# A change to a kernel

A Trainium2 kernel in raw Bass. Each change is traced through the code before it is run; then its result is given, and at the end why.

## The inputs

From the reference program:

~~~python
kernel_name = 'mk_gnn_preln_d4_gnn_r32_cd4fd2'
~~~

The reference program's inputs, by name, type and shape:

~~~text
x: float32 [3125, 64]
src: int32 [53125]
dst: int32 [53125]
edge_attr_64: float32 [53125, 64]
edge_weight: float32 [53125]
L1_gnn_W: float32 [64, 64]
L1_gnn_b: float32 [64]
L2_gnn_W_self: float32 [64, 64]
L2_gnn_W_neigh: float32 [64, 64]
L3_gnn_msg_W1: float32 [192, 128]
L3_gnn_msg_b1: float32 [128]
L3_gnn_msg_W2: float32 [128, 64]
L3_gnn_msg_b2: float32 [64]
L3_gnn_node_W1: float32 [128, 128]
L3_gnn_node_b1: float32 [128]
L3_gnn_node_W2: float32 [128, 64]
L3_gnn_node_b2: float32 [64]
L3_gnn_ln_scale: float32 [64]
L3_gnn_ln_offset: float32 [64]
~~~

## The kernel

This version passes the check below. Parts that the changes do not touch are left out, as marked.

~~~python
from contextlib import ExitStack
import concourse.bass as bass
from concourse import mybir
F32 = mybir.dt.float32
F16 = mybir.dt.float16
BF16 = mybir.dt.bfloat16
I32 = mybir.dt.int32
ALU = mybir.AluOpType
ACT = mybir.ActivationFunctionType
AX = mybir.AxisListType
N = 3125
E = 53125
D = 64
HID = 128
P = 128
NC = -(-N // P)
NPAD = NC * P
LASTN = N - (NC - 1) * P
T = -(-E // P)
# ... lines 20 to 29 left out
assert T == G * Q * IT
WIDE = -(-N // 16) * 16
LAST_ROWS = WIDE - (NC - 1) * P
PAIRS = T // 2
PW = 20
PC = NC * PW
# ... lines 36 to 42 stand in the diff
NO_KEY = 512
GW = 64
GROUPS = T // G
EARLY = 3 * 4 * P + 12
# ... lines 47 to 53 stand in the diff
PASS_DEG, PASS_L0, PASS_L1, PASS_L2, PASS_L3 = 0, 1, 4, 5, 6
NPASS = 7
def general_path(nc, sem, base_row, x, src, dst, edge_attr, edge_weight, w1, b1, w2s, w2n, mw1, mb1, mw2, mb2,
                 nw1, nb1, nw2, nb2, ln_scale, ln_offset, out):
    with ExitStack() as ctx:
        def sb(name, shape, dt=F32):
            return ctx.enter_context(nc.sbuf_tensor(name, shape, dt))
# ... lines 61 to 63 left out
        raw_dst = sb("general_raw_dst", [P, 4, P], I32)
        raw_src = sb("general_raw_src", [P, 4, P], I32)
# ... lines 66 to 69 left out
        src_i = sb("general_src_i", [P, 4 * P], I32)
        wcol = sb("general_wcol", [P, 4 * P])
        ident = sb("general_ident", [P, P])
        iota_i = sb("general_iota_i", [P, P], I32)
        iota_row = sb("general_iota_row", [P, P])
        iota_ip = sb("general_iota_ip", [P, 1], I32)
        iota_p = sb("general_iota_p", [P, 1])
# ... lines 77 to 98 left out
        cur = sb("general_cur", [GP, NC, D])
# ... lines 100 to 104 left out
        deg = sb("general_deg", [GP, NC, 2])
# ... lines 106 to 125 left out
        seg = ctx.enter_context(nc.psum_tensor("general_seg", [P, 4, 512], F32))
# ... lines 127 to 134 left out
        seg_done = [sem(f"seg_done{q}") for q in range(Q)]
# ... lines 136 to 141 left out
        hid_done = [sem(f"hid_done{r}") for r in range(2)]
        hid_ready = [sem(f"hid_ready{r}") for r in range(2)]
        msg_done = [sem(f"msg_done{r}") for r in range(2)]
        msg_ready = [sem(f"msg_ready{r}") for r in range(2)]
        acc_step = sem("acc_step")
        dve_chain = sem("dve_chain")
# ... lines 148 to 153 left out
        ev = sem
        def on_sync(sp):
# ... lines 156 to 176 left out
            for k in range(6):
                sp.wait_ge(table_ready, k + 1)
                sp.dma_start(table.rearrange("(p c) d -> p c d", c=NC), cur[:, :, :]).then_inc(table_stored, 16)
# ... lines 180 to 183 left out
            def l3_loads(it, q, base, edges):
                sp.wait_ge(seg_done[q], 1 + PASS_L3 * IT + it)
                if edges == G * P:
                    sp.dma_start(X[:, q, :, D:2 * D],
                                 edge_attr[bass.ds(base * P, G * P), :].rearrange("(j e) d -> e j d", e=P)).then_inc(edges_loaded[q], 16)
                else:
                    whole = edges // P
                    sp.dma_start(X[:, q, 0:whole, D:2 * D],
                                 edge_attr[base * P:(base + whole) * P, :].rearrange("(j e) d -> e j d", e=P)).then_inc(tail_loaded, 16)
                    sp.wait_ge(tail_loaded, 16)
                    sp.dma_start(X[0:edges - whole * P, q, whole, D:2 * D],
                                 edge_attr[(base + whole) * P:E, :]).then_inc(edges_loaded[q], 16)
                sp.dma_start(drel_bc[:, q, :], drel_flat[bass.ds(base * P, G * P)].partition_broadcast(P)).then_inc(drel_loaded[q], 16)
# ... lines 197 to 199 left out
                for j in range(G):
                    sp.dma_start(prw[:, q, j, :], pr_table[bass.ds(nodes[j], W), :]).then_inc(prw_loaded[q], 16)
# ... lines 202 to 209 left out
        def on_gpsimd(pool):
# ... lines 211 to 214 left out
            pool.iota(iota_i[:, :], [[1, P]], base=0, channel_multiplier=0).then_inc(pool_chain, 1)
            pool.iota(iota_ip[:, :], [[1, 1]], base=0, channel_multiplier=1).then_inc(pool_chain, 1)
            pool.wait_ge(pool_chain, 3)
            pool.affine_select(out=ident[:, :], in_=ident[:, :], compare_op=ALU.not_equal, fill=1.0,
                               base=0, pattern=[[-1, P]], channel_multiplier=1).then_inc(fills, 1)
            pool.tensor_copy(iota_row[:, :], iota_i[:, :]).then_inc(fills, 1)
            pool.tensor_copy(iota_p[:, :], iota_ip[:, :]).then_inc(fills, 1)
# ... lines 222 to 228 left out
            def gathers(g):
                pool.wait_ge(table_stored, 16 * (g + 1))
                with pool.Fori(0, IT) as it:
                    for q in range(Q):
                        pool.wait_ge(idx_ready[q], g * IT + it + 1)
                        pool.wait_ge(seg_done[q], 1 + (g + 1) * IT + it)
                        pool.sem_inc(gathers_begun, 1)
                        for j in range(G):
                            pool.indirect_dma_start(
                                out=X[:, q, j, 0:D], out_offset=None, in_=table,
                                in_offset=bass.IndirectOffsetOnAxis(ap=idx[:, q, j:j + 1], axis=0)).then_inc(gathered[q], 16)
# ... lines 240 to 252 left out
        def evacuate_h(act, layer):
            for k in range(ROUNDS):
                chunks = min(4, NC - 4 * k)
                act.wait_ge(ev(f"h_ps_{layer}"), k + 1)
                nc.scalar.copy(h_t[:, 4 * k:4 * k + chunks, :],
                               seg[0:D, k % 4, 0:chunks * GP].rearrange("d (c p) -> d c p", p=GP)).then_inc(ev(f"h_t_{layer}"), 1)
# ... lines 259 to 315 left out
        def on_tensor(pe):
# ... lines 317 to 404 left out
            with pe.Fori(0, IT) as it:
                for s in range(Q + 3):
# ... lines 407 to 427 left out
                    if 2 <= s <= Q + 1:
# ... lines 429 to 437 left out
                        op.then_inc(msg_done[r], 1)
                    if s >= 3:
# ... lines 440 to 447 left out
                        op.then_inc(seg_done[q], 1)
# ... lines 449 to 464 left out
        def on_vector(dve):
            dve.sem_inc(acc_step, Q * G)
            links = [0]
            pows = [0]
            def link(op):
                links[0] += 1
                op.then_inc(dve_chain, 1)
                dve.wait_ge(dve_chain, links[0])
# ... lines 473 to 493 left out
            def edge_pass(n, weighted=False, acc=acc_t, rows=D, l3=False):
                with dve.Fori(0, IT) as it:
                    for q in range(Q):
                        base = it * (Q * G) + q * G
                        dve.wait_ge(seg_done[q], 1 + n * IT + it)
# ... lines 499 to 506 left out
                        if l3:
                            dve.wait_ge(drel_loaded[q], (it + 1) * 16)
                            dve.tensor_scalar(onehot_t[:, q, :], drel_bc[:, q, :], iota_p[:, 0:1], None, ALU.is_equal).then_inc(onehot_t_ready[q], 1)
                    for q in range(Q):
                        base = it * (Q * G) + q * G
# ... lines 512 to 515 left out
                        dve.wait_ge(seg_done[q], 1 + n * IT + it + 1)
                        for j in range(G):
                            dve.wait_ge(acc_step, Q * G + n * T + base + j)
                            window = acc[:, bass.ds(nodes[j], W)]
                            dve.tensor_tensor(window, window, seg[0:rows, bank, j * W:(j + 1) * W], ALU.add).then_inc(acc_step, 1)
            dve.wait_ge(ld_edges, 9 * 16)
            dve.tensor_copy(src_t[:, :, :], raw_src[:, :, :]).then_inc(ev("src_t_ready"), 1)
            dve.tensor_tensor(drel_t[:, :, :], raw_dst[:, :, :], raw_dst[:, :, 0:1].broadcast_to([P, 4, P]), ALU.subtract).then_inc(ev("drel_t_ready"), 1)
# ... lines 524 to 555 left out
            for g in range(3):
                clear_acc()
                dve.sem_inc(table_ready, 1)
# ... lines 559 to 570 left out
            dve.sem_inc(table_ready, 1)
# ... lines 572 to 574 left out
            dve.tensor_tensor(cur[:, :, :], cur[:, :, :], big_nodes, ALU.add).then_inc(ev("conv1_in"), 1)
            for k in range(ROUNDS):
                chunks = min(4, NC - 4 * k)
                dve.wait_ge(ev("conv1_ps"), k + 1)
                dve.tensor_copy(h_t[:, 4 * k:4 * k + chunks, :],
                                seg[0:D, k % 4, 0:chunks * GP].rearrange("d (c p) -> d c p", p=GP)).then_inc(ev("conv1_t"), 1)
# ... lines 581 to 587 left out
            dve.sem_inc(table_ready, 1)
            dve.sem_inc(ev("h_L2"), 1)
# ... lines 590 to 601 left out
            dve.sem_inc(table_ready, 1)
            dve.sem_inc(ev("h_L3"), 1)
# ... lines 604 to 612 left out
def dense_path(nc, sem, base_row, pair_row, x, src, dst, edge_attr, edge_weight, w1, b1, w2s, w2n, mw1, mb1, mw2, mb2,
               nw1, nb1, nw2, nb2, ln_scale, ln_offset, out):
    with ExitStack() as ctx:
        def sb(name, shape, dt=F32):
            return ctx.enter_context(nc.sbuf_tensor(name, shape, dt))
# ... lines 618 to 621 left out
        A = sb("A", [P, NC, AW], F16)
        a_words = A[:, :, :].rearrange("p s d -> p (s d)").bitcast(F32)
        carved = {"prep": 0, "l3": 0}
        def carve(phase, n):
            at = carved[phase]
            carved[phase] = at + n
            assert at + n <= NC * AW // 2
            return a_words[:, at:at + n]
        raw_dst, raw_src, raw_w = (carve("prep", 4 * P) for _ in range(3))
        group_base, pair_base, next_base = (carve("prep", 4).bitcast(I32) for _ in range(3))
        assert carved["prep"] <= EARLY
        raw_dst, raw_src = raw_dst.bitcast(I32), raw_src.bitcast(I32)
        src_lo, src_hi = (carve("prep", 4 * P).bitcast(I32) for _ in range(2))
        drel_t, src_t, dst_t, key_r_t, key_l_t, key_b_t, key_rest = (carve("prep", 4 * P) for _ in range(7))
        below = carve("prep", 4 * THR)
        starts = carve("prep", THR)
        group_base_f = carve("prep", 4)
        w2_cat = carve("prep", 2 * D)[0:D, :]
# ... lines 640 to 646 stand in the diff
        iota_r = sb("iota_r", [P, PC], F16)
        chunk_start = sb("chunk_start", [P, NC])
        ones = sb("ones", [P, 1])
# ... lines 650 to 654 left out
        cur = sb("cur", [P, NC, D])
        pair = sb("pair", [P, NC * 2 * D])
        acc_mem = sb("acc_mem", [P, (8 * PC + 2 * 8 * P + 4 * TK) // 2])
# ... lines 658 to 661 left out
        deg = sb("deg", [P, NC, 4])
# ... lines 663 to 666 left out
        idx = sb("idx", [P, Q, G], I32)
        key_r, dst_c = (pair[:, k * TK:(k + 1) * TK] for k in range(2))
        small = pair[:, 2 * TK:NC * D].bitcast(F16)
# ... lines 670 to 677 stand in the diff
        onehot1 = pair[:, Q * G * D:Q * G * (D + GW)].rearrange("p (q j w) -> p q j w", q=Q, j=G)
        turn1 = pair[0:D, Q * G * (D + GW):Q * G * (D + GW) + 2 * 4 * P].rearrange("p (r e) -> p r e", r=2)
        h_nb = pair[:, :].rearrange("p (c d) -> p c d", d=2 * D)
        nb = h_nb[:, :, 0:D]
        hs = h_nb[:, :, D:2 * D]
        acc_h = acc_mem[:, :].bitcast(F16)
        hot_l_at = 8 * PC
        w_parts_at = hot_l_at + 2 * 8 * P
        hot_r = acc_h[:, 0:hot_l_at].rearrange("p (t c) -> p t c", t=8)
        hot_l = acc_h[:, hot_l_at:w_parts_at].rearrange("p (h v k) -> p h v k", h=2, k=8)
        w_parts = acc_mem[:, :].bitcast(BF16)[:, w_parts_at:w_parts_at + 4 * TK].rearrange("p (t v) -> p t v", v=4)
        half = NC * 2 * D
        x_parts = [m.bitcast(F16)[:, 0:half].rearrange("p (s k d) -> p s k d", k=2, d=D)
                   for m in (acc_mem[:, 0:half // 2], pair[:, 0:half // 2])]
        sums_t = acc_mem[:, half // 2:half // 2 + 2 * 4 * P].rearrange("p (r e) -> p r e", r=2)
        squared, roots, roots_step = (acc_mem[:, half // 2 + 2 * 4 * P + 2 * NC * i:half // 2 + 2 * 4 * P + 2 * NC * (i + 1)].rearrange("p (k c) -> p k c", k=2)
# ... lines 694 to 700 stand in the diff
        onehot_t = carve("l3", Q * G * P)[0:GW, :].rearrange("p (q e) -> p q e", q=Q)
        drel_bc = carve("l3", Q * G * P)[0:GW, :].rearrange("p (q e) -> p q e", q=Q)
        prw = carve("l3", Q * HID)[0:GW, :].rearrange("p (q h) -> p q h", q=Q)
# ... lines 704 to 723 left out
        turn2_ring = acc_mem[:, 0:2 * 4 * P].rearrange("p (r e) -> p r e", r=2)
        scratch = a_words[:, NC * AW // 2 - NC * D:NC * AW // 2].rearrange("p (c d) -> p c d", d=D)
        big = ctx.enter_context(nc.psum_tensor("big", [P, 4, 512], F32))
        seg = ctx.enter_context(nc.psum_tensor("seg", [P, 4, 512], F32))
        big_nodes = big[:, :, :].rearrange("p a b -> p (a b)")[:, 0:NC * D].rearrange("p (c d) -> p c d", d=D)
        banks = [big[:, b, :] for b in range(4)] + [seg[:, b, :] for b in range(4)]
        ld_edges, ld_x, ld_w, ld_l3 = sem("dense_ld_edges"), sem("dense_ld_x"), sem("dense_ld_w"), sem("ld_l3")
        fills = sem("dense_fills")
        pads = sem("dense_pads")
# ... lines 733 to 740 stand in the diff
        onehot_ready = [sem(f"onehot_ready{q}") for q in range(Q)]
        seg_done = [sem(f"seg_done{q}") for q in range(Q)]
        edges_loaded = [sem(f"edges_loaded{q}") for q in range(Q)]
# ... lines 744 to 748 left out
        hid_done = [sem(f"hid_done{r}") for r in range(2)]
        hid_ready = [sem(f"hid_ready{r}") for r in range(2)]
        msg_done = [sem(f"msg_done{r}") for r in range(2)]
        msg_ready = [sem(f"msg_ready{r}") for r in range(2)]
        acc_step = sem("acc_step")
        dve_chain = sem("dve_chain")
# ... lines 755 to 758 left out
        ev = sem
# ... lines 760 to 763 left out
        def load_nodes(eng, row, at, n, top):
            _, v = nc.values_load_multi_w_load_instructions(
                row[0:1, bass.ds(at, n)], engines=[eng.engine], min_val=0, max_val=top,
                skip_runtime_bounds_check_because="node or tile numbers, bounded where they were made")
            return v
# ... lines 769 to 773 left out
        def load_edges(sp):
# ... lines 775 to 777 left out
            for c in range(4):
                groups = min(P // G, GROUPS - c * P // G)
# ... lines 780 to 794 left out
        def load_bases(act):
# ... lines 796 to 807 left out
            nc.scalar.copy(st_d[:, 0:1], ones[:, :]).then_inc(fills, 1)
        def on_sync(sp):
# ... lines 810 to 815 left out
            for k, cols in enumerate(HALVES):
                sp.wait_ge(table_ready, k + 1)
                sp.dma_start(table_nodes[:, cols, :], cur[:, cols, :]).then_inc(table_stored, 16)
# ... lines 819 to 835 left out
            def l3_loads(it, q, base, edges):
                sp.wait_ge(hid_done[q % 2], 1 + 2 * it + q // 2)
                if edges == G * P:
                    sp.dma_start(X[:, q, :, D:2 * D],
                                 edge_attr[bass.ds(base * P, G * P), :].rearrange("(j e) d -> e j d", e=P)).then_inc(edges_loaded[q], 16)
                else:
                    whole = edges // P
                    sp.dma_start(X[:, q, 0:whole, D:2 * D],
                                 edge_attr[base * P:(base + whole) * P, :].rearrange("(j e) d -> e j d", e=P)).then_inc(tail_loaded, 16)
                    sp.wait_ge(tail_loaded, 16)
                    sp.dma_start(X[0:edges - whole * P, q, whole, D:2 * D],
                                 edge_attr[(base + whole) * P:E, :]).then_inc(edges_loaded[q], 16)
                sp.dma_start(drel_bc[:, q, :], drel_flat[bass.ds(base * P, G * P)].partition_broadcast(GW)).then_inc(drel_loaded[q], 16)
                node = load_nodes(sp, base_row, base, 1, N - 1)[0]
                sp.dma_start(prw[:, q, :], pr_table[bass.ds(node, GW), :]).then_inc(prw_loaded[q], 16)
# ... lines 851 to 861 left out
        def pad_edges(pool):
# ... lines 863 to 868 left out
            pool.memset(xs[:, NC - 1, :], 0.0).then_inc(ev("x_padded"), 1)
            pool.memset(ident[:, :], 0.0).then_inc(ev("ident_cleared"), 1)
            pool.wait_ge(ev("ident_cleared"), 1)
# ... lines 872 to 878 stand in the diff
            pool.memset(ones[:, :], 1.0).then_inc(fills, 1)
            pool.memset(hot_l[:, 1, :, :], 0.0).then_inc(fills, 1)
        def on_gpsimd(pool):
            pool_links = [0]
            def pool_link(op):
                pool_links[0] += 1
                op.then_inc(pool_chain, 1)
                pool.wait_ge(pool_chain, pool_links[0])
            def gathers(g, rows, slot_free):
                pool.wait_ge(table_stored, 32 * (g + 1))
                with pool.Fori(0, IT) as it:
                    for q in range(Q):
                        pool.wait_ge(idx_ready[q], g * IT + it + 1)
                        slot_free(it, q)
                        pool.sem_inc(gathers_begun, 1)
                        for j in range(G):
                            pool.indirect_dma_start(
                                out=rows[:, q, j, 0:D], out_offset=None, in_=table,
                                in_offset=bass.IndirectOffsetOnAxis(ap=idx[:, q, j:j + 1], axis=0)).then_inc(gathered[q], 16)
            def rows_summed(it, q):
                pool.wait_ge(seg_done[q], 1 + it)
# ... lines 900 to 902 left out
            pool_link(pool.tensor_copy(group_base_f, group_base))
            pool.wait_ge(ev("dst_t_ready"), 1)
            pool.tensor_tensor(drel_t.rearrange("p (c e) -> p c e", e=P), dst_t.rearrange("p (c e) -> p c e", e=P),
                               group_base_f.rearrange("p (c a) -> p c a", a=1).broadcast_to([P, 4, P]),
                               ALU.subtract).then_inc(ev("drel_t_ready"), 1)
            pool.memset(w_parts[:, T:TK, :], 0.0)
            pool.memset(w_parts[:, 0:T, 0], 1.0)
            pool.wait_ge(ev("mean0_ready"), 1)
            pool.tensor_tensor(total, xs[:, :, :], per_node(st_c), ALU.subtract).then_inc(ev("centred0"), 1)
# ... lines 912 to 917 left out
            pool_link(pool.tensor_copy(w_parts[:, 0:T, 1], wcol[:, 0:T]))
            pool_link(pool.tensor_tensor(w_res, wcol[:, 0:T], w_parts[:, 0:T, 1], ALU.subtract))
            pool_link(pool.tensor_copy(w_parts[:, 0:T, 2], w_res))
            pool_link(pool.tensor_tensor(w_res, w_res, w_parts[:, 0:T, 2], ALU.subtract))
# ... lines 922 to 932 stand in the diff
            gathers(0, rows1, rows_summed)
            gathers(1, X, rows_transposed)
        def steps(eng, stages):
            longest = max(lag for lag, _ in stages)
            peeled = -(-longest // Q)
            def one_step(it, s, first, last):
                for lag, f in stages:
                    if first <= s - lag < last:
# ... lines 941 to 943 left out
            with eng.Fori(peeled, IT) as it:
# ... lines 945 to 948 left out
        def copy_idx(it, q):
            nc.scalar.copy(idx[:, q, :], src_i[:, bass.ds(it * (Q * G) + q * G, G)]).then_inc(idx_ready[q], 1)
        def on_scalar(act):
            for free in x_t_ready + hid_ready + msg_ready:
                act.sem_inc(free, 1)
            act.sem_inc(window_kept, 4)
            act.wait_ge(ld_edges, 13 * 16)
            nc.scalar.copy(dst_t, raw_dst).then_inc(ev("dst_t_ready"), 1)
            act.wait_ge(ev("src_lo_ready"), 1)
            nc.scalar.copy(key_l_t, src_lo).then_inc(ev("key_l_t_ready"), 1)
            nc.scalar.copy(src_t, raw_src).then_inc(ev("src_t_ready"), 1)
            for n, b, t in ((5, 4, drel[:, :]), (6, 6, wcol[:, :])):
                act.wait_ge(ev("cols_ps"), n)
                nc.scalar.copy(t, banks[b][:, 0:TK]).then_inc(ev("edge_cols"), 1)
            act.wait_ge(ev("w2_ps"), 1)
            nc.scalar.copy(w2_t[:, :], banks[7][:, 0:D]).then_inc(ev("edge_cols"), 1)
# ... lines 965 to 977 stand in the diff
                for k in range(ROUNDS):
                    cols = min(4 * P, WIDE - 4 * k * P)
                    act.wait_ge(ev("sums_ps"), n * ROUNDS + k + 1)
                    if n * ROUNDS + k >= 2:
                        act.wait_ge(ev("sums_nodes"), n * ROUNDS + k - 1)
                    nc.scalar.copy(sums_t[:, k % 2, 0:cols], seg[:, 2 + k % 2, 0:cols]).then_inc(ev("sums_t"), 1)
# ... lines 984 to 988 left out
            for k in range(ROUNDS):
# ... lines 990 to 993 left out
                nc.scalar.copy(turn1[:, k % 2, 0:n], seg[0:D, k % 2, 0:n]).then_inc(ev("conv1_t"), 1)
            with act.Fori(1, IT) as it:
                for q in range(Q):
                    act.wait_ge(seg_done[q], 1 + it)
                    copy_idx(it, q)
            for q in range(Q):
                act.wait_ge(seg_done[q], 1 + IT)
                copy_idx(0, q)
            copy_sums(3)
            for k in range(ROUNDS):
# ... lines 1004 to 1007 left out
                nc.scalar.copy(turn2_ring[:, k % 2, 0:n], seg[:, k % 2, 0:n]).then_inc(ev("h_t_L2"), 1)
            for k in range(ROUNDS):
                n = min(4, NC - 4 * k) * P
                act.wait_ge(ev("h_ps_L3"), k + 1)
                nc.scalar.copy(h_t[:, 4 * k * P:4 * k * P + n], seg[D:2 * D, k % 4, 0:n]).then_inc(ev("h_t_L3"), 1)
# ... lines 1013 to 1018 left out
            act.sem_inc(ev("pr_ready"), 1)
# ... lines 1020 to 1025 left out
            def copy_rows(it, q):
                r, k = q % 2, it * 2 + q // 2
                act.wait_ge(transposed[r], k + 3)
                act.wait_ge(hid_done[r], k + 2)
                nc.scalar.copy(x_t[:, r, :], big[:, r, :]).then_inc(x_t_ready[r], 1)
            def hidden(it, q):
                r, k = q % 2, it * 2 + q // 2
                act.wait_ge(hid_done[r], k + 3)
                act.wait_ge(msg_done[r], k + 1)
                nc.scalar.activation(hid_t[:, r, :], big[:, 2 + r, :], ACT.Relu, bias=mb1_sb).then_inc(hid_ready[r], 1)
            def message(it, q):
                r, k = q % 2, it * 2 + q // 2
                act.wait_ge(msg_done[r], k + 2)
                if q >= 2:
                    act.wait_ge(seg_done[q - 2], 2 + IT + it)
                else:
                    act.wait_ge(seg_done[q + 2], 1 + IT + it)
                nc.scalar.activation(msg[:, r, :, :], seg[:, 2 + r, 0:G * D].rearrange("p (j d) -> p j d", d=D),
                                     ACT.Relu).then_inc(msg_ready[r], 1)
            steps(act, [(0, next_idx), (3, copy_rows), (4, hidden), (5, message)])
            for k in range(ROUNDS):
                n = min(4, NC - 4 * k) * P
                act.wait_ge(ev("y1_ps"), k + 1)
                if k >= 2:
# ... lines 1050 to 1056 stand in the diff
            pe.sem_inc(window_built, PS)
            for free in transposed:
                pe.sem_inc(free, 2)
            pe.wait_ge(fills, FILLS)
# ... lines 1061 to 1070 left out
            for c in range(4):
                op = nc.tensor.matmul(banks[7][0:1, P:P + THR], ones[:, :], below[:, c * THR:(c + 1) * THR], start=(c == 0), stop=(c == 3))
# ... lines 1073 to 1078 left out
            pe.wait_ge(ld_w, 16 * 4)
            pe.wait_ge(ev("ranges_ready"), 1)
            nc.tensor.transpose(banks[7][:, 0:D], w2_cat[:, :], ident[0:D, 0:D]).then_inc(ev("w2_ps"), 1)
# ... lines 1082 to 1089 stand in the diff
                        pe.wait_ge(lanes_ready, it * 2 + (h + 1))
                    pe.wait_ge(hot_r_ready, it * PS + (k + 1))
                    pe.wait_ge(window_kept, it * PS + (k + 1))
                    for j in range(2):
                        nc.tensor.matmul(big[:, k % 4, 0:PC], hot_l[:, h, :, (2 * k + j) % 8], hot_r[:, 2 * (k % 4) + j, :],
                                         start=(j == 0), stop=(j == 1))
# ... lines 1096 to 1116 stand in the diff
                earlier = [0, len(PIECES), len(PIECES) + ROUNDS, len(PIECES) + 2 * ROUNDS][n]
                def turn_round(k):
                    pe.wait_ge(ev("sums_t"), n * ROUNDS + k + 1)
# ... lines 1120 to 1159 left out
            with pe.Fori(0, IT) as it:
                for q in range(Q):
# ... lines 1162 to 1167 left out
                    op.then_inc(seg_done[q], 1)
# ... lines 1169 to 1215 left out
            def hidden_sums(it, q):
# ... lines 1217 to 1222 left out
                nc.tensor.matmul(big[:, 2 + r, :], prw[:, q, :], onehot_t[:, q, :], start=False, stop=True).then_inc(hid_done[r], 1)
            def message_sums(it, q):
# ... lines 1225 to 1231 left out
                op.then_inc(msg_done[r], 1)
            def window_sums(it, q):
# ... lines 1234 to 1240 left out
                op.then_inc(seg_done[q], 1)
            steps(pe, [(0, turn_rows), (1, hidden_sums), (2, message_sums), (3, window_sums)])
            pe.wait_ge(acc_step, Q + 2 * GROUPS)
            for k in range(ROUNDS + 1):
                if k < ROUNDS:
# ... lines 1246 to 1249 left out
                    nc.tensor.matmul(seg[:, k % 4, 0:n], nw1_ah, acc_mem[:, cols], start=True, stop=True).then_inc(ev("y1_ps"), 1)
# ... lines 1251 to 1256 left out
        def on_vector(dve):
            dve.sem_inc(acc_step, Q)
            links = [0]
            def link(op):
                links[0] += 1
                op.then_inc(dve_chain, 1)
                dve.wait_ge(dve_chain, links[0])
# ... lines 1264 to 1287 left out
            def one_hots(n, onehot, weighted, it, q):
                dve.wait_ge(seg_done[q], it + (1 + n * IT))
# ... lines 1290 to 1297 left out
            def add_window(n, bank, it, q):
                node = load_nodes(dve, base_row, it * (Q * G) + q * G, 1, N - 1)[0]
                dve.wait_ge(seg_done[q], it + (2 + n * IT))
                dve.wait_ge(acc_step, it * Q + (Q + n * GROUPS + q))
                window = acc_t[:, bass.ds(node, GW)]
                dve.tensor_tensor(window, window, seg[0:D, bank, 0:GW], ALU.add).then_inc(acc_step, 1)
            def receivers(it, q):
                dve.wait_ge(hid_done[q % 2], 1 + 2 * it + q // 2)
                dve.wait_ge(drel_loaded[q], (it + 1) * 16)
                dve.tensor_scalar(onehot_t[:, q, :], drel_bc[:, q, :], iota_p[0:GW, 0:1], None, ALU.is_equal).then_inc(onehot_t_ready[q], 1)
# ... lines 1308 to 1317 left out
            dve.tensor_tensor(rows_of(key_r_t), rows_of(key_rest), per_tile(pair_base), ALU.subtract).then_inc(ev("key_r_t_ready"), 1)
# ... lines 1319 to 1322 left out
            for c in range(4):
                op = dve.tensor_scalar(below[:, c * THR:(c + 1) * THR], starts, dst_t[:, c * P:c * P + 1], None, ALU.is_gt)
# ... lines 1325 to 1329 left out
            dve.tensor_copy(key_r, banks[1][:, 0:TK])
            dve.tensor_copy(key_l, banks[2][:, 0:T])
            dve.memset(key_b[:, 0:1], NO_KEY)
            dve.tensor_copy(key_b[:, 1:PAIRS], banks[3][:, 1:T - 1].rearrange("p (q two) -> p q two", two=2)[:, :, 0])
            link(dve.tensor_copy(dst_c, banks[0][:, 0:TK]))
            dve.sem_inc(ev("keys_ready"), 1)
            dve.wait_ge(ev("counts_ps"), 1)
            link(dve.tensor_scalar(first_row[:, :], banks[7][0:1, P:P + THR], 1.0, 0.0, ALU.subtract, ALU.max))
            dve.sem_inc(ev("ranges_ready"), 1)
            def same_as(out_, keys, lanes, wide):
# ... lines 1340 to 1346 stand in the diff
                    same_as(hot_b[:, h, :, :], key_b[:, bass.ds(it * PS + 4 * h, 4)], NC, 4).then_inc(lanes_ready, 1)
                    for k in range(4 * h, 4 * h + 4):
                        dve.wait_ge(window_built, it * PS + (k + 5))
                        for j in range(2):
# ... lines 1351 to 1378 stand in the diff
            link(dve.tensor_scalar(st_c[:, :], deg[:, :, 0], 0.0, None, ALU.is_gt))
            invsqrt(roots, squared, roots_step)
            link(dve.tensor_tensor(dinv0[:, :], roots[:, 1, :], st_c[:, :], ALU.mult))
            link(dve.tensor_tensor(st_b[:, :], roots[:, 0, :], dinv0[:, :], ALU.mult))
            for cols in PIECES:
                link(dve.scalar_tensor_tensor(cur[:, cols, :], total[:, cols, :], 0.0, per_node(st_b)[:, cols, :], ALU.max, ALU.mult))
                split_features(0, cur[:, cols, :], hop[:, cols, :], cols)
                dve.sem_inc(ev("parts_ready"), 1)
            link(dve.tensor_copy(st_b[:, :], roots[:, 0, :]))
            link(dve.scalar_tensor_tensor(total, total, 0.0, per_node(st_b), ALU.max, ALU.mult))
            link(dve.tensor_tensor(dinv0sq[:, :], dinv0[:, :], dinv0[:, :], ALU.mult))
            link(dve.reciprocal(rdeg[:, :], rdeg[:, :]))
            link(dve.tensor_reduce(st_c[:, :], deg[:, :, 1:4], AX.X, ALU.add))
            link(dve.tensor_scalar(deg[:, :, 1], st_c[:, :], 1.0, None, ALU.add))
            link(dve.tensor_scalar(dinv1[:, :], deg[:, :, 1], 0.0, None, ALU.is_gt))
            link(dve.tensor_tensor(st_c[:, :], deg[:, :, 1], dinv1[:, :], ALU.mult))
            link(dve.tensor_tensor(st_c[:, :], st_c[:, :], dinv1[:, :], ALU.subtract))
# ... lines 1396 to 1398 left out
            for n in range(3):
                for k in range(ROUNDS):
# ... lines 1401 to 1407 left out
                    if n < 2:
                        parts = x_parts[(n + 1) % 2]
                        link(dve.tensor_tensor(cur[rows, cols, :], sums, per_node(dinv0sq)[rows, cols, :], ALU.mult))
                        dve.sem_inc(ev("sums_read"), 1)
# ... lines 1412 to 1414 left out
                        dve.sem_inc(ev("parts_ready"), 1)
                    else:
                        dve.sem_inc(ev("sums_read"), 1)
# ... lines 1418 to 1426 left out
            dve.sem_inc(ev("conv1_in"), 1)
# ... lines 1428 to 1437 left out
            for cols in PIECES:
                link(dve.scalar_tensor_tensor(hs[:, cols, :], hs[:, cols, :], 0.0, per_node(st_b)[:, cols, :], ALU.max, ALU.mult))
                split_features(0, hs[:, cols, :], cur[:, cols, :], cols)
                dve.sem_inc(ev("parts_ready"), 1)
            link(dve.memset(nb[:, NC - 1, :], 0.0))
            for k in range(ROUNDS):
# ... lines 1444 to 1448 left out
                dve.sem_inc(ev("sums_read"), 1)
            dve.sem_inc(ev("nb_ready"), 1)
            dve.sem_inc(ev("adjacency_over"), 1)
# ... lines 1452 to 1461 left out
            dve.sem_inc(ev("h_L3"), 1)
# ... lines 1463 to 1469 left out
            dve.sem_inc(ev("mb2_ready"), 1)
# ... lines 1471 to 1479 left out
            for cols in HALVES:
                link(dve.tensor_tensor(cur[:, cols, :], cur[:, cols, :], per_node(st_b)[:, cols, :], ALU.mult))
                dve.tensor_tensor(xs[:, cols, :], xs[:, cols, :], cur[:, cols, :], ALU.add).then_inc(ev("out_ready"), 1)
        return {'load_edges': load_edges, 'load_bases': load_bases, 'pad_edges': pad_edges, 'early_done': early_done, 'sync': on_sync, 'gpsimd': on_gpsimd, 'scalar': on_scalar, 'tensor': on_tensor, 'vector': on_vector}
def build(nc, *args):
    dst = args[2]
    with ExitStack() as ctx:
        sems = {}
        def sem(name):
            if name not in sems:
                sems[name] = ctx.enter_context(nc.semaphore(name))
            return sems[name]
        base_row = ctx.enter_context(nc.sbuf_tensor("base_row", [1, T + G], I32))
        pair_row = ctx.enter_context(nc.sbuf_tensor("pair_row", [1, PAIRS], I32))
        crowded = ctx.enter_context(nc.sbuf_tensor("crowded", [1, 1], I32))
        base_loaded, base_steps, crowded_ready = sem("base_loaded"), sem("base_steps"), sem("crowded_ready")
        with nc.sbuf_tensor("early_loads", [P, EARLY], F32), \
                nc.sbuf_tensor("tile_block", [1, T], I32) as tile_block, nc.sbuf_tensor("same", [1, 4, T], F32) as same:
            pass
        general = general_path(nc, sem, base_row[:, :], *args)
        dense = dense_path(nc, sem, base_row[:, :], pair_row[:, :], *args)
# ... lines 1501 to 1508 left out
        def _(sp):
            sp.dma_start(base_row[:, 0:FULL], dst[0:FULL * P].rearrange("(a t e) -> a t e", a=1, e=P)[:, :, 0],
                         allow_slow_non_contiguous=True).then_inc(base_loaded, 16)
            sp.dma_start(base_row[:, FULL:T], dst[FULL * P:FULL * P + 1].rearrange("(a t) -> a t", a=1)).then_inc(base_loaded, 16)
# ... lines 1513 to 1539 left out
            with pe.Else():
                dense["tensor"](pe)
        @block.vector
        def _(dve):
# ... lines 1544 to 1556 stand in the diff
            dve.tensor_scalar(same[:, 3, :], same[:, 3, :], GW - 0.5, None, ALU.is_gt).then_inc(base_steps, 1)
            dve.wait_ge(base_steps, 11)
            dve.tensor_reduce(crowded[:, :], same[:, :, :].rearrange("a k t -> a (k t)"), AX.X, ALU.max).then_inc(crowded_ready, 1)
            with dve.If(is_crowded(dve)):
# ... lines 1561 to 1586 left out
~~~

## The check

Each version is built for the chip and then run in the instruction-level simulator with its race detector on. The run must end, and the outputs must be finite and agree with the reference within bounds. A version can fail by a data race, a semaphore race, a deadlock, NaN or inf, wrong values, a read of memory that it has not written, or a refusal by the build. The simulator fills memory that was never written with NaN and refuses most reads of bytes that still belong to an earlier tile.

## Change 1, to the kernel above

~~~diff
--- before.py
+++ after.py
@@ -36,7 +36,10 @@
 PS = 8
 ITB = PAIRS // PS
 AW = N - 1 + PW
-KC, KG = 20, 5
+KC = 20
+SUB, KS = 32, 6
+SUBS = P // SUB
+KD = SUBS * KS
 TK = T + KC
 LOW = 2048.0
 NOWHERE = 4000
@@ -47,7 +50,7 @@
 HALVES = (slice(0, 12), slice(12, NC))
 PIECES = (slice(0, 7), slice(7, 13), slice(13, 19), slice(19, NC))
 BANKS = tuple(slice(4 * k, min(4 * k + 4, NC)) for k in range(ROUNDS))
-THR = 32
+THR = SUBS * NC
 FILLS = 9
 assert PAIRS == PS * ITB and AW % 2 == 0 and AW >= WIDE and THR >= NC
 GP = 125
@@ -640,7 +643,6 @@
         drel = sb("drel", [P, TK])
         src_i = sb("src_i", [P, TK], I32)
         wcol = sb("wcol", [P, TK])
-        first_row = sb("first_row", [1, THR], I32)
         ident = sb("ident", [P, P])
         iota_p = sb("iota_p", [P, 1])
         iota_8 = sb("iota_8", [P, P, 8], F16)
@@ -670,8 +672,9 @@
         key_l = small[:, 0:T]
         key_b = small[:, T:T + PAIRS]
         hot_b = small[:, T + PAIRS:T + PAIRS + 2 * NC * 4].rearrange("p (h v k) -> p h v k", h=2, k=4)
-        rel = small[:, T + PAIRS + 2 * NC * 4:T + PAIRS + 2 * NC * 4 + KC]
-        assert T + PAIRS + 2 * NC * 4 + KC <= 2 * (NC * D - 2 * TK)
+        rel = small[:, T + PAIRS + 2 * NC * 4:T + PAIRS + 2 * NC * 4 + KD]
+        first_row = pair[0:1, NC * D - THR:NC * D].bitcast(I32)
+        assert T + PAIRS + 2 * NC * 4 + KD <= 2 * (NC * D - 2 * TK - THR)
         total = pair[:, NC * D:2 * NC * D].rearrange("p (c d) -> p c d", d=D)
         hop = pair[:, 0:NC * D].rearrange("p (c d) -> p c d", d=D)
         rows1 = pair[:, 0:Q * G * D].rearrange("p (q j d) -> p q j d", q=Q, j=G)
@@ -694,7 +697,10 @@
                                       for i in range(3))
         acc_t = acc_mem[0:D, :]
         h_t = acc_mem[D:2 * D, 0:NPAD]
-        hot_d = cur[:, :, :].rearrange("p c d -> p (c d)").bitcast(F16)[:, 0:KG * 4 * P].rearrange("p (g v k) -> p g v k", g=KG, k=4)
+        cur_h = cur[:, :, :].rearrange("p c d -> p (c d)").bitcast(F16)
+        hot_d = cur_h[:, 0:SUB * KD].rearrange("p (v k) -> p v k", k=KD)
+        iota_d = cur_h[:, SUB * KD:2 * SUB * KD].rearrange("p (v u k) -> p v u k", u=SUBS, k=KS)
+        w_near = cur_h[:, 2 * SUB * KD:2 * SUB * KD + 4 * KD].bitcast(BF16).rearrange("p (t v) -> p t v", v=4)
         w_res = src_i[:, 0:T].bitcast(F32)
         X = carve("l3", Q * G * 2 * D).rearrange("p (q j d) -> p q j d", q=Q, j=G)
         onehot3 = carve("l3", Q * G * GW).rearrange("p (q j w) -> p q j w", q=Q, j=G)
@@ -733,8 +739,7 @@
         drel_stored = sem("drel_stored")
         lanes_ready, hot_r_ready = sem("lanes_ready"), sem("hot_r_ready")
         window_built, window_kept = sem("window_built"), sem("window_kept")
-        hot_d_ready = [sem(f"hot_d_ready{g}") for g in range(KG)]
-        hot_d_used = [sem(f"hot_d_used{g}") for g in range(KG)]
+        hot_d_ready, hot_d_used = sem("hot_d_ready"), sem("hot_d_used")
         bases_loaded = sem("bases_loaded")
         gathered = [sem(f"gathered{q}") for q in range(Q)]
         idx_ready = [sem(f"idx_ready{q}") for q in range(Q)]
@@ -872,7 +877,7 @@
             pool.affine_select(out=ident[:, :], in_=ident[:, :], compare_op=ALU.not_equal, fill=1.0,
                                base=0, pattern=[[-1, P]], channel_multiplier=1).then_inc(fills, 1)
             for tile, pattern, per_partition in (
-                    (starts, [[P, THR]], 0), (iota_p[:, :], [[1, 1]], 1), (iota_8[:, :, :], [[1, P], [0, 8]], 0),
+                    (starts, [[SUB, THR]], 0), (iota_p[:, :], [[1, 1]], 1), (iota_8[:, :, :], [[1, P], [0, 8]], 0),
                     (iota_r[:, :], [[1, PC]], 0), (chunk_start[:, :], [[P, NC]], 0)):
                 pool.iota(tile, pattern, base=0, channel_multiplier=per_partition,
                           allow_small_or_imprecise_dtypes=True).then_inc(fills, 1)
@@ -922,11 +927,17 @@
             pool_link(pool.tensor_copy(w_parts[:, 0:T, 3], w_res))
             pool.sem_inc(ev("w_parts_ready"), 1)
             pool.wait_ge(ev("ranges_ready"), 1)
+            pool.wait_ge(ev("variances0"), 1)
+            pool_link(pool.iota(iota_d, [[1, SUB], [SUB, SUBS], [0, KS]], base=0, channel_multiplier=0, allow_small_or_imprecise_dtypes=True))
             def chunk_distance(c):
-                first = load_nodes(pool, first_row, c, 1, T)[0]
-                pool.wait_ge(hot_d_ready[KG - 1], c)
-                pool.tensor_tensor(rel, dst_c[:, bass.ds(first, KC)],
-                                   chunk_start[:, bass.ds(c, 1)].broadcast_to([P, KC]), ALU.subtract).then_inc(ev("rel_ready"), 1)
+                firsts = load_nodes(pool, first_row, c * SUBS, SUBS, T)
+                pool.wait_ge(hot_d_ready, c)
+                for u in range(SUBS):
+                    pool.tensor_tensor(rel[:, u * KS:(u + 1) * KS], dst_c[:, bass.ds(firsts[u], KS)],
+                                       chunk_start[:, bass.ds(c, 1)].broadcast_to([P, KS]), ALU.subtract).then_inc(ev("rel_ready"), 1)
+                pool.wait_ge(hot_d_used, c)
+                for u in range(SUBS):
+                    pool.tensor_copy(w_near[:, u * KS:(u + 1) * KS, :], w_parts[:, bass.ds(firsts[u], KS), :]).then_inc(ev("w_near_ready"), 1)
             chunk_distance(0)
             with pool.Fori(1, NC) as c:
                 chunk_distance(c)
@@ -965,13 +976,19 @@
             act.wait_ge(ev("centred0"), 1)
             nc.scalar.activation(cur[:, :, :], total, ACT.Square).then_inc(ev("squares0"), 1)
             act.wait_ge(ev("edges_cleared"), 1)
-            with act.Fori(0, ITB) as it:
+            def keep_windows(it, degrees):
                 bases = load_nodes(act, pair_row, it * PS, PS, N - 1)
                 for k in range(PS):
                     act.wait_ge(window_built, it * PS + (PS + 1 + k))
                     act.wait_ge(window_kept, it * PS + (k + 4))
                     nc.scalar.copy(A[:, :, bass.ds(bases[k], PW)],
                                    big[:, k % 4, 0:PC].rearrange("p (s d) -> p s d", d=PW)).then_inc(window_kept, 1)
+                    if degrees and k == PS - 2:
+                        act.wait_ge(hot_d_used, it)
+                        nc.scalar.copy(deg[:, bass.ds(it - 1, 1), :], seg[:, 0:1, 0:4]).then_inc(ev("deg_kept"), 1)
+            keep_windows(0, False)
+            with act.Fori(1, ITB) as it:
+                keep_windows(it, True)
             act.wait_ge(ev("w_parts_ready"), 1)
             nc.scalar.copy(src_i[:, :], banks[5][:, 0:TK]).then_inc(ev("src_kept"), 1)
             def copy_sums(n):
@@ -1050,7 +1067,7 @@
                     act.wait_ge(ev("y1_used"), k - 1)
                 nc.scalar.activation(y1_t[:, k % 2, 0:n], seg[:, k % 4, 0:n], ACT.Relu, bias=nb1_sb).then_inc(ev("y1_ready"), 1)
         def on_tensor(pe):
-            for free in seg_done + hid_done + msg_done + hot_d_used:
+            for free in seg_done + hid_done + msg_done:
                 pe.sem_inc(free, 1)
             for free in hid_done:
                 pe.sem_inc(free, 1)
@@ -1082,8 +1099,6 @@
             pe.wait_ge(ev("edge_cols"), 3)
             pe.wait_ge(ev("keys_ready"), 1)
             def windows(it, degrees):
-                first = load_nodes(pe, first_row, it - 1, 1, T)[0] if degrees else None
-                groups = 0
                 for k in range(PS):
                     h = k // 4
                     if k % 4 == 0:
@@ -1096,21 +1111,19 @@
                     last = 2 * k - 1 if k else 15
                     nc.tensor.matmul(big[:, k % 4, 0:PC].rearrange("p (s d) -> p s d", d=PW)[:, :, 0], hot_l[:, last // 8, :, last % 8],
                                      hot_b[:, h, :, k % 4], start=False, stop=True, skip_group_check=True).then_inc(window_built, 1)
-                    while degrees and groups < (k + 1) * KG // PS:
-                        g = groups
-                        pe.wait_ge(hot_d_ready[g], it)
-                        for j in range(4):
-                            t = 4 * g + j
-                            op = nc.tensor.matmul(seg[:, 0, bass.ds((it - 1) * 4, 4)], hot_d[:, g, :, j], w_parts[:, bass.ds(first + t, 1), :],
-                                                  start=(t == 0), stop=(t == KC - 1))
-                        op.then_inc(hot_d_used[g], 1)
-                        groups += 1
+                    if degrees and k == PS - 3:
+                        pe.wait_ge(hot_d_ready, it)
+                        pe.wait_ge(ev("w_near_ready"), it * SUBS)
+                        pe.wait_ge(ev("deg_kept"), it - 1)
+                        for u in range(SUBS):
+                            for t in range(u * KS, (u + 1) * KS):
+                                op = nc.tensor.matmul(seg[u * SUB:(u + 1) * SUB, 0, 0:4], hot_d[:, :, t], w_near[:, t, :],
+                                                      start=(t == u * KS), stop=(t == (u + 1) * KS - 1))
+                        op.then_inc(hot_d_used, 1)
             windows(0, False)
-            pe.wait_ge(ev("w_parts_ready"), 1)
             with pe.Fori(1, ITB) as it:
                 windows(it, True)
             pe.wait_ge(window_kept, PAIRS + 4)
-            pe.sem_inc(ev("degrees_ps"), 1)
             def dense_sums(n):
                 parts = x_parts[n % 2 if n < 3 else 0]
                 pieces = PIECES if n in (0, 3) else BANKS
@@ -1340,7 +1353,6 @@
                 return dve.tensor_tensor(out_, keys.rearrange("p (a k) -> p a k", a=1).broadcast_to([P, lanes, wide]),
                                          iota_8[:, 0:lanes, 0:wide], ALU.is_equal)
             def window_hots(it, degrees):
-                groups = 0
                 for h in range(2):
                     dve.wait_ge(window_built, it * PS + (5 + 4 * h))
                     same_as(hot_l[:, h, :, :], key_l[:, bass.ds(it * (2 * PS) + 8 * h, 8)], P, 8)
@@ -1351,28 +1363,25 @@
                             op = dve.tensor_scalar(hot_r[:, 2 * (k % 4) + j, :], iota_r[:, :],
                                                    key_r[:, bass.ds(it * (2 * PS) + 2 * k + j, 1)], None, ALU.is_equal)
                         op.then_inc(hot_r_ready, 1)
-                        if degrees and groups == 0:
-                            dve.wait_ge(ev("rel_ready"), it)
-                        while degrees and groups < (k + 1) * KG // PS:
-                            dve.wait_ge(hot_d_used[groups], it)
-                            same_as(hot_d[:, groups, :, :], rel[:, 4 * groups:4 * groups + 4], P, 4).then_inc(hot_d_ready[groups], 1)
-                            groups += 1
+                        if degrees and k == 2:
+                            dve.wait_ge(ev("rel_ready"), it * SUBS)
+                            dve.wait_ge(hot_d_used, it - 1)
+                            dve.tensor_tensor(hot_d, rel.rearrange("p (a k) -> p a k", a=1).broadcast_to([P, SUB, KD]),
+                                              iota_d.rearrange("p v u k -> p v (u k)"), ALU.is_equal).then_inc(hot_d_ready, 1)
             window_hots(0, False)
             dve.wait_ge(ev("squares0"), 1)
             link(dve.tensor_reduce(st_c[:, :], cur[:, :, :], AX.X, ALU.add))
+            dve.sem_inc(ev("variances0"), 1)
             link(dve.tensor_copy(join[0:D, :], ident[0:D, 0:D]))
             link(dve.tensor_scalar(join[D:2 * D, :], ident[D:2 * D, D:2 * D], 1.0 / LOW, None, ALU.mult))
             with dve.Fori(1, ITB) as it:
                 window_hots(it, True)
-            dve.wait_ge(ev("degrees_ps"), 1)
-            for g in range(KG):
-                dve.wait_ge(hot_d_used[g], 1 + NC)
+            dve.wait_ge(ev("deg_kept"), NC)
             def split_features(buf, value, rest, cols):
                 parts = x_parts[buf]
                 link(dve.tensor_copy(parts[:, cols, 0, :], value))
                 link(dve.tensor_tensor(rest, value, parts[:, cols, 0, :], ALU.subtract))
                 link(dve.tensor_scalar(parts[:, cols, 1, :], rest, LOW, None, ALU.mult))
-            link(dve.tensor_copy(deg[:, :, :], seg[:, 0, 0:4 * NC].rearrange("p (c a) -> p c a", a=4)))
             link(dve.tensor_scalar(squared[:, 0, :], st_c[:, :], 1.0 / D, EPS, ALU.mult, ALU.add))
             link(dve.tensor_scalar(squared[:, 1, :], deg[:, :, 0], 1.0, None, ALU.max))
             link(dve.tensor_copy(rdeg[:, :], squared[:, 1, :]))
@@ -1544,13 +1553,13 @@
             dve.memset(base_row[:, T:T + G], N - 1).then_inc(base_steps, 1)
             dve.memset(same[:, :, :], 0.0).then_inc(base_steps, 1)
             dve.wait_ge(base_loaded, 32)
-            dve.tensor_scalar(tile_block[:, :], base_row[:, 0:T], 7, None, ALU.logical_shift_right).then_inc(base_steps, 1)
+            dve.tensor_scalar(tile_block[:, :], base_row[:, 0:T], 5, None, ALU.logical_shift_right).then_inc(base_steps, 1)
             dve.wait_ge(base_steps, 3)
             dve.tensor_copy(pair_row[:, :], base_row[:, 0:T:2]).then_inc(base_steps, 1)
             dve.tensor_tensor(same[:, 0, 0:PAIRS], base_row[:, 2:T + 2:2], base_row[:, 0:T:2], ALU.subtract).then_inc(base_steps, 1)
             dve.tensor_copy(same[:, 0, PAIRS:PAIRS + 1], base_row[:, 0:1]).then_inc(base_steps, 1)
             dve.tensor_tensor(same[:, 1, 0:PAIRS - 1], base_row[:, 1:T - 1:2], base_row[:, 2:T:2], ALU.is_equal).then_inc(base_steps, 1)
-            dve.tensor_tensor(same[:, 2, 0:T - KC + 1], tile_block[:, 0:T - KC + 1], tile_block[:, KC - 1:T], ALU.is_equal).then_inc(base_steps, 1)
+            dve.tensor_tensor(same[:, 2, 0:T - KS + 1], tile_block[:, 0:T - KS + 1], tile_block[:, KS - 1:T], ALU.is_equal).then_inc(base_steps, 1)
             dve.tensor_tensor(same[:, 3, :], base_row[:, G:T + G], base_row[:, 0:T], ALU.subtract).then_inc(base_steps, 1)
             dve.wait_ge(base_steps, 9)
             dve.tensor_scalar(same[:, 0, :], same[:, 0, :], PW - 0.5, None, ALU.is_gt).then_inc(base_steps, 1)
~~~

### Trace

1. The hunks in order.
   - Constants: KG goes, SUB=32, KS=6, SUBS=4, KD=24. N=3125 gives NC=25, and E=53125 gives T=416, PAIRS=208, ITB=26, TK=436.
   - THR goes from 32 to 4*25=100, which alters `below`, `starts` and `first_row`.
   - `first_row` moves from its own tensor to `pair[0:1, 1500:1600]`, and `rel` widens to 24.
   - `hot_d`, the new `iota_d` and the new `w_near` are carved from `cur`.
   - `hot_d_ready` and `hot_d_used` become single semaphores.
   - `starts` steps by 32.
   - Pool: an iota into `iota_d`, a wait on `variances0`, and four `rel` and four `w_near` pieces per chunk.
   - ACT: a peeled first window round, and a copy of `seg[:, 0:1, 0:4]` into `deg`.
   - PE: 24 matmuls per chunk into quadrants of seg bank 0; `degrees_ps` and a wait on `w_parts_ready` are removed.
   - DVE: one `hot_d` compare per chunk and a new `variances0`; its copy of `deg` is removed.
   - Crowding test: shift by 5, distance KS-1.

2. Space and overlaps. `small` covers words 872 to 1600 of `pair`. Its carving ends at fp16 element 416+208+200+24=848, word 872+424=1296. `first_row` starts at word 1500, and the assertion reads 848 <= 1256. `total` starts at 1600. `cur` holds 3200 fp16 elements: `hot_d` takes 0..767, `iota_d` 768..1535, `w_near` 1536..1631. These are disjoint. `below` and `starts` grow by 340 words in the `prep` carving of 39300, with about 6000 in use. Counts land in `banks[7][0:1, 128:228]`, inside 512 columns and clear of columns 0:64. The code that clears A is left out.

3. Do six tiles hold every edge of a 32-node block? `first_row` is the number of tiles starting below s, less one, floored at 0. Tiles that can hold the block are that one plus those starting inside it. The test compares `tile_block[:, 0:411]` with `tile_block[:, 5:416]`, so six starts in one block send the run to the general path. At most five remain, plus one is six. For s=0 the count is 0, first is 0, and at most five tiles start there. For s=3168 the count is at most 416, first 415, and 415+6=421 is within 436; `w_parts[:, T:TK, :]` is cleared. The declared maximum 416 gives 422, also inside.

4. Does the compare line up? `rel` at u*6+k is destination minus chunk start. The iota pattern `[[1, SUB], [SUB, SUBS], [0, KS]]` puts v+32u at (v,u,k), at most 127 and exact in fp16. Larger distances may round but stay far above 127. `hot_d[:, :, t]` is [128,32] and `w_near[:, t, :]` is [128,4]; each u writes `seg[32u:32u+32, 0, 0:4]`. Shapes agree, and the fp16 and bf16 operand pair is the old one.

5. Is the PSUM write legal? Output starts 0, 32, 64 and 96 are the column tiles the Trainium skill allows in its TensorE page. Its PSUM page limits what a start matmul clears to the bank and the quadrants it writes, so `start=(t == u * KS)` in quadrant 1 does not disturb quadrant 0. Column tiles may share a bank on disjoint partitions. `op.then_inc(hot_d_used, 1)` sits on the last matmul only; matmuls complete in program order, so it covers all 24.

6. Can `cur` be overwritten too early? ACT writes squares there. DVE reduces them under `link`, then does `dve.sem_inc(ev("variances0"), 1)`. Pool waits for that before the iota, so squares are consumed first. The iota is under `pool_link`, and DVE's first `hot_d` compare waits `rel_ready` 4, which follows that wait. The iota is therefore visible.

7. Semaphore values by hand.
   - Pool c=0: `hot_d_ready` 0, `rel_ready` becomes 4, `hot_d_used` 0, `w_near_ready` becomes 4.
   - it=1: DVE waits `rel_ready` 4 and `hot_d_used` 0, making `hot_d_ready` 1. PE after k=5 waits 1, `w_near_ready` 4 and `deg_kept` 0, making `hot_d_used` 1. ACT after window 6 waits 1, writes `deg[:, 0]`, making `deg_kept` 1.
   - Pool c=1: waits `hot_d_ready` 1 before rewriting `rel` and `hot_d_used` 1 before rewriting `w_near`.
   - it=13: DVE waits 52 and 12; PE waits 13, 52 and 12; ACT waits 13.
   - it=25: DVE waits 100 and 24; PE waits 25, 100 and 24. `deg_kept` reaches 25=NC.
   Pool makes chunks 0..24 and the loops run 1..25, so counts match. Each semaphore has one incrementing engine. The old seed on `hot_d_used` is gone, consistent with the unseeded waits.

8. Is there a cycle? PE asks for `hot_d` after window 5, while DVE makes it at k=2, before `hot_r` for k=3. DVE's wait for `hot_d_used` it-1 concerns PE's previous round, k=5, which precedes window 7 of that round. ACT's wait follows its window 6 copy, and PE issues the degrees before windows 6 and 7. Pool's waits look only at the previous chunk. `variances0` needs round 0 of `window_hots` and `squares0`, which needs `centred0`, signalled by Pool earlier; ACT reaches `keep_windows(0, False)` without needing Pool's chunk work. No cycle appears among the printed waits.

9. Does ACT's read meet another access of seg bank 0? PE waits `deg_kept` it-1 before its next writes there. Earlier contents of `banks[4]` are gone by `pe.wait_ge(ev("edge_cols"), 3)`. `banks[5]`, still live, is seg bank 1. After the loop, `pe.wait_ge(window_kept, PAIRS + 4)` needs ACT's window 7 copy, which follows the last degree copy in ACT's strict FIFO.

10. Peeled ACT round: `window_kept` starts at 4, round 0 brings it to 12, and it=1, k=0 waits 8+4=12. `window_built` waits 17, which is 8 seeded plus 9. Both match.

11. Removed waits. PE no longer reads `w_parts`; Pool copies it, having written it itself on the same partitions, with the later `pool_link` waits in between. Pool's core hazard concerns partitions of a different core, so it does not arise. `first_row` is written under `link` before `ranges_ready`, which Pool waits for; only Pool now loads it.

12. Does later reuse overtake? DVE waits `deg_kept` NC before `split_features` writes `hop`, over `first_row` and `rel`, and before it writes `cur` and `x_parts[0]`, over `w_parts`. `deg_kept` 25 follows `hot_d_used` 25, which follows `w_near_ready` 100 and hence Pool's last loads and copies. That wait also orders DVE's reads of `deg`.

13. No fault is found. The riskiest new access is `w_near` and `hot_d` living in `cur`; `pool.wait_ge(ev("variances0"), 1)` opens that use and `dve.wait_ge(ev("deg_kept"), NC)` closes it. Residual risk lies in left-out lines that clear A or touch `pair`. The forecast is that the version passes.

Verdict before the run: it passes the check (chance of passing: 84 in 100).

### Result

The version failed with a data race.

~~~text
RaceCondition: Single-core race (core 0)
WRITE(acc_mem) without proper synchronization with prior op READ(acc_mem) which is PE instruction #1256, but this WRITE is only synchronized with PE instructions through #1254.
Prior Instruction I-3638 :  PE Matmult out=[dt.float32@big_set+1536:[[2048, 128], [1, 500]]] in=[dt.float16@acc_mem_set+3500:[[7792, 128], [1, 500]], dt.float16@acc_mem_set+5031:[[7792, 128], [8, 128]]] start_tensor_calc=False stop_tensor_calc=True tile_size=(128, 128) tile_position=(0, 0) 
Current Instruction I-7794 : DVE TensorScalarPtr wait:S[deg_kept]>=25 out=[dt.float32@acc_mem_set+2624:[[3896, 128], [1, 25]]] in=[dt.float32@st_c_set:[[25, 128], [1, 25]], 0.015625, 0.00001] op0=AluOpType.mult reverse0=False op1=AluOpType.add reverse1=False apply_transpose=False is_tensor_scalar_addr=False is_scalar_tensor_tensor=False is_tensor_tensor_scan=False negate_second_output=False  update:S[dve_chain]++1
~~~

## Trying a fix

PE #1256 reads `acc_mem` at 3500 (`hot_r` tile 7) and 5031 (`hot_l`, h=1, k=7) and writes `big` bank 3: it is the j=1 matmul of window 7, last round. DVE's I-7794 writes `squared` at fp32 word 2624, fp16 element 5248, inside `hot_l`'s second half. Its wait, `deg_kept` 25, follows ACT's window 6 copy, hence PE only through #1254, window 6's `hot_b` matmul. The change replaced `dve.wait_ge(ev("degrees_ps"), 1)`, which PE signalled after `window_kept` PAIRS + 4. A repair must order DVE after the whole of window 7, including its `hot_b` read in `pair`, which `hop` overwrites. Waiting for `window_kept` beside `deg_kept` covers every later reuse and ACT's last write of `A`, as before; `deg_kept` must stay for the degrees.

~~~diff
--- before.py
+++ after.py
@@ -1378,4 +1378,5 @@
                 window_hots(it, True)
             dve.wait_ge(ev("deg_kept"), NC)
+            dve.wait_ge(window_kept, PAIRS + 4)
             def split_features(buf, value, rest, cols):
                 parts = x_parts[buf]
~~~

ACT's final window copy waits for `window_built` 216, 8 seeded plus 208, so all matmuls of window 7 are complete before `window_kept` reaches 4 + 208 = 212. DVE waits for exactly that total, and ACT needs nothing from DVE after `window_hots`, so no cycle arises. The write to `squared` and the later writes to `pair` and `acc_mem` are then ordered. What remains is a fault hidden behind the first, in left-out lines or in the degree values, which the run had not yet compared. Chance of passing: 86 in 100.

The patched version passed the check.

The patched version passed in simulation and was not run on a chip. The added wait cures the fault: window 7's matmuls finish before DVE writes. It gives up any overlap of DVE's statistics with ACT's last window copy, as before the change; waiting for `window_built` 216 would cover the PE reads named. That "`deg_kept` must stay" was not tested, and the printed code speaks against it: `window_kept` 212 comes after the last degree copy in ACT's strict FIFO.

## Why change 1 failed

The rule comes from the message and the code: a write by one engine must be ordered after another engine's last read of the old contents of those bytes. Before the change, PE's signal at the end of the phase carried that order to DVE for every window. A chip could be harmed: the Trainium skill's architecture page calls unsynchronised concurrent access a real hazard. How often DVE would arrive so early was not measured.

The trace in hindsight. Step 12 is wrong. It took "DVE waits `deg_kept` NC" as ordering all later reuse, but tested only the degree buffers. It never placed `squared` or asked which windows `deg_kept` 25 covers; the printed `k == PS - 2` leaves window 7 out.

Step 12 is also false in placing `x_parts[0]` over `w_parts`: it spans words 0 to 1599 of `acc_mem`, over `hot_r`, while `w_parts` starts at 3024. It missed that `hop` covers `hot_b`, words 1184 to 1283 of `pair`.

Step 11 lists removed waits but omits `degrees_ps`, one that carried this order, though step 1 had named it. Step 9 does see that PE waits `window_kept`, but that wait no longer reaches DVE. Step 2's figure of about 6000 words for the `prep` carving should be 6788; nothing depends on it. Step 13 is wrong to find no fault and to place the residual risk in left-out lines, since the lines that decide this race are printed.

To carry over. When a wait at the end of a phase is replaced by one signalled inside the last iteration, list the instructions, on every engine, that the new signal does not order before the wait. Check their operands, by offset, against every buffer the waiting engine writes next, and their outputs against what it reads next.
